# A change to a kernel

A Trainium2 kernel in raw Bass. Each change is traced through the code before it is run; then its result is given, and at the end why.

## The inputs

From the reference program:

~~~python
kernel_name = 'mk_xattn_ffn_d1_seqx_r4_ed9e60'
~~~

The reference program's inputs, by name, type and shape:

~~~text
x: float32 [2, 1024, 256]
ctx_1024: float32 [2, 154, 256]
L0_xattn_Wq: float32 [16, 256, 16]
L0_xattn_bq: float32 [16, 16]
L0_xattn_Wk: float32 [16, 256, 16]
L0_xattn_bk: float32 [16, 16]
L0_xattn_Wv: float32 [16, 256, 16]
L0_xattn_bv: float32 [16, 16]
L0_xattn_Wo: float32 [256, 256]
L0_xattn_bo: float32 [256]
L0_ffn_router_w: float32 [8, 256]
L0_ffn_w1: float32 [8, 1024, 256]
L0_ffn_w2: float32 [8, 256, 1024]
~~~

## The kernel

This version passes the check below. Parts that the changes do not touch are left out, as marked.

~~~python
import math
import numpy as np
import concourse.bass as bass
from concourse import mybir
from contextlib import ExitStack, nullcontext
B, S, D = 2, 1024, 256
KEYS = 154
HEADS, DK = 16, 16
E, HID = 8, 1024
TOK = B * S
P = 128
TILES = TOK // P
# ... lines 13 to 15 left out
GROUPS = HEADS // GH
QUADS = HEADS // 4
PAIRED = HEADS // 2
MACROS = TILES // 2
RING = 4
PAIR = 2 * P
PAIRS = (2 * TOK + E * (PAIR - 1)) // PAIR
SLOTS = 2 * PAIRS
ROW = D + 2
PICKS = 2 * TILES
# ... lines 26 to 30 left out
def xattn_moe_kernel(nc, x, ctxT, wq, bq, wk, bk, wv, bv, wo, bo, rwT, wexp,
                     ident, headmask, before, em8, count, tilecode, lane, out):
    fp32, f32r = mybir.dt.float32, mybir.dt.float32r
    bf16, fp16, i32 = mybir.dt.bfloat16, mybir.dt.float16, mybir.dt.int32
    ALU, ACT, AX = mybir.AluOpType, mybir.ActivationFunctionType, mybir.AxisListType
    rows = nc.dram_tensor("rows", [TOK + P, ROW], fp32).ap()
    qd = nc.dram_tensor("qd", [RING, 2, 32, PAIRED, PAIR], fp32).ap()
    md = nc.dram_tensor("md", [RING, 4 * PAIRED, PAIR], fp32).ap()
    with ExitStack() as ctx:
        def sb(name, shape, dt=fp32):
            return ctx.enter_context(nc.sbuf_tensor(name, shape, dt))
        def sem(name):
            return ctx.enter_context(nc.semaphore(name))
        id_sb = sb("id_sb", [P, P])
        mask_sb = sb("mask_sb", [P, GH])
        before_sb = sb("before_sb", [P, P])
        before_bf = sb("before_bf", [P, P], bf16)
        ones_bf = sb("ones_bf", [P, P], bf16)
        em8_sb = sb("em8_sb", [P, E])
        count_sb = sb("count_sb", [P, P])
        tilecode_sb = sb("tilecode_sb", [P, PICKS])
        lane_sb = sb("lane_sb", [P, 1])
# ... lines 53 to 61 left out
        XS = sb("XS", [P, TILES * D])
        xs = XS[:, :].rearrange("p (t d) -> p t d", t=TILES)
        LG = sb("LG", [P, TILES, E])
        HT = 2 * HJ * PAIR
        KBW = 2 * W1 + 4 * W2 + HT
        KB = sb("KB", [P, KBW], f32r)
        ws1 = KB[:, 0:2 * W1].rearrange("p (s w) -> p s w", s=2)
# ... lines 69 to 73 left out
        KS = kb_part(0, (B, PAIRED, 2 * KEYS), "b p k", b=B, p=PAIRED)
# ... lines 75 to 78 left out
        VP = sb("VP", [P, (B + 2) * 768 + 5 * 4 * P])
# ... lines 80 to 84 left out
        wraw1 = VP[:, 0:2 * W1].rearrange("p (e w) -> p e w", e=2)
# ... lines 86 to 94 left out
        KT = big[:, o2:o2 + GROUPS * B * KEYS].rearrange("p (g n) -> p g n", g=GROUPS)
# ... lines 96 to 111 left out
        OT = sb("OT", [P, GROUPS, PAIR])
        x1 = sb("x1", [P, 2, 2, D])
        st2 = sb("st2", [P, 2, 2, 6])
        mv2 = sb("mv2", [P, 2, 2, 4])
        xn2 = sb("xn2", [P, 2, 2, D])
# ... lines 117 to 147 stand in the diff
        tok_i = sb("tok_i", [P, SLOTS], i32)
# ... lines 149 to 154 stand in the diff
        t_split = sb("t_split", [1, PAIRS], i32)
        XG = big[:, WB:WB + 4 * ROW].rearrange("p (u c) -> p u c", u=4)
        xgT = sb("xgT", [P, 2, 2, KC, PAIR], f32r)
        wrow = sb("wrow", [P, 4, 2, 4])
        gtok = sb("gtok", [P, 4], i32)
# ... lines 160 to 168 left out
        ps_s = [ctx.enter_context(nc.psum_tensor(f"ps_s{u}", [P, 2, 512], fp32)) for u in range(2)]
# ... lines 170 to 175 stand in the diff
            return ps_a if m == 2 else ps_c
        ps_v = [ps_t[1], ps_t[0]]
        ld_k, ld_v, ld_q, ld_w, ld_c, ld_xa, ld_xb, ld_x0, ld_x1 = (sem(n) for n in
            ("ld_k", "ld_v", "ld_q", "ld_w", "ld_c", "ld_xa", "ld_xb", "ld_x0", "ld_x1"))
        zero_made, zero_stored, wts_made, wts_stored = (sem(n) for n in ("zero_made", "zero_stored", "wts_made", "wts_stored"))
        const_made, v_zeroed, kr_zeroed = (sem(n) for n in ("const_made", "v_zeroed", "kr_zeroed"))
# ... lines 182 to 198 left out
        bT_psum, rec_made, heads_made, hT_psum, OT_made = (sem(n) for n in
            ("bT_psum", "rec_made", "heads_made", "hT_psum", "OT_made"))
        xb_made, wo_psum, x1_made = sem("xb_made"), sem("wo_psum"), sem("x1_made")
        x1_stored = [sem(f"x1_stored{u}") for u in range(2)]
        xr_stored = [sem(f"xr_stored{u}") for u in range(2)]
# ... lines 204 to 212 stand in the diff
        xgT_psum, xgT_made, gtok_made, wr1, wrow_made = (sem(n) for n in
            ("xgT_psum", "xgT_made", "gtok_made", "wr1", "wrow_made"))
        up_psum, hid_made, hidT_lo, xgT_hi = (sem(n) for n in
            ("up_psum", "hid_made", "hidT_lo", "xgT_hi"))
        down_psum, low_made, ys_made, added = sem("down_psum"), sem("low_made"), sem("ys_made"), sem("added")
        dve_passed, pool_passed = sem("dve_passed"), sem("pool_passed")
        block = ctx.enter_context(nc.Block())
        def steps(step, last_steps=None):
            for m in range(0, MACROS if last_steps else MACROS + 2):
                step(m, lambda d: 0 <= m + d < MACROS)
            if last_steps:
                last_steps()
        def by_memory(m):
            return m // RING + int(m % RING > 0)
        LAST = MACROS - 1
        def value_bank(m, n):
            return (ps_s[n][:, 0, :] if m == LAST else (ps_a, ps_c)[n][:, :]).rearrange("p (q n) -> p q n", q=2)
        def tiles_of(t, m):
            return t[2 * m * P:(2 * m + 2) * P, :].rearrange("(i p) d -> p i d", p=P)
        PARTS1 = [slice(k * HID + h * (HID // 2), k * HID + (h + 1) * (HID // 2)) for h in range(2) for k in range(KC)]
        NP1 = len(PARTS1)
# ... lines 234 to 247 left out
        def table(t, s):
            return t[0:1, s:s + 1] if isinstance(s, int) else t[0:1, bass.ds(s, 1)]
# ... lines 250 to 257 left out
        def _(sp):
            sp.dma_start(ctx_sb, ctxT.rearrange("(c p) n -> p c n", p=P)).then_inc(ld_k, 16)
            sp.dma_start(wk_sb, wk.rearrange("(c p) n -> p c n", p=P)).then_inc(ld_k, 16)
            sp.dma_start(bk_sb[:, :], bk.rearrange("(g p) -> p g", p=P),
                         allow_slow_non_contiguous=True).then_inc(ld_k, 16)
# ... lines 263 to 273 left out
            def queries(m):
                u = m % RING
                if by_memory(m) > 1:
                    sp.wait_ge(qs_loaded[u], 32 * (by_memory(m) - 1))
                sp.wait_ge(q_lo_made, m + 1)
                for r in range(4):
                    sp.dma_start(qd[u, :, :, 2 * r:2 * r + 2, :].rearrange("s l g n -> l s g n"),
                                 Q2[32 * r:32 * r + 32, m % 2, :, :, :]).then_inc(qd_stored[u], 16)
            def maxima(m):
                u = m % RING
                if m >= RING:
# ... lines 285 to 306 stand in the diff
                if e:
                    sp.wait_ge(w1_loaded, 16 * e)
                sp.dma_start(wraw1[:, e % 2, :], wexp[e, :, 0:W1]).then_inc(w1_loaded, 16)
                if e >= 2:
                    sp.wait_ge(w2_lo, e - 1)
# ... lines 312 to 321 stand in the diff
            for e in range(2, E):
                load_expert(e)
        @block.gpsimd
        def _(pool):
            pool.memset(ones_bf[:, :], 1.0).then_inc(const_made, 1)
# ... lines 327 to 335 left out
            def wait_alone(s, n):
                pool.wait_ge(s, n)
                if not isinstance(n, int):
                    pool.sem_inc(pool_passed, 1)
# ... lines 340 to 397 left out
            def middle_keys(b):
                pool.wait_ge(km_hi, 2 * b + 2)
                for r in range(4):
                    if r:
                        pool.wait_ge(ks_mid, 4 * b + r)
# ... lines 403 to 408 stand in the diff
            rstd(0, mv1, var1_made, rstd1_made)
# ... lines 410 to 421 left out
            def step(m, has):
# ... lines 423 to 438 left out
                    low_queries(m + 4)
# ... lines 440 to 454 stand in the diff
                                        bass.IndirectOffsetOnAxis(gtok[:, n:n + 1], 0)).then_inc(xg_loaded[u % 2], 16)
# ... lines 456 to 470 stand in the diff
            for h in range(2):
# ... lines 472 to 491 left out
        def _(act):
# ... lines 493 to 595 left out
            def last_heads(i):
# ... lines 597 to 603 stand in the diff
                if i == 0:
# ... lines 605 to 612 stand in the diff
                    last_heads(i)
                for i in range(2):
                    last_xn2T(i)
            def step(m, has):
# ... lines 617 to 646 left out
                            high_keys(1, (j - 1) // 2)
# ... lines 648 to 657 stand in the diff
                act.wait_ge(w1_loaded, 16 * e + 16)
                for cols in PARTS1[2 * h:2 * h + 2]:
                    act.activation(ws1[:, 0, cols], raw(wraw1, e, cols), ACT.Copy).then_inc(w1_hi, 1)
            def split_w2(e, par):
                act.wait_ge(w2_loaded, 16 * e + 16)
                dst = ws2[:, par, 0, :] if isinstance(par, int) else ws2[:, bass.ds(par, 1), 0, :].squeeze(1)
# ... lines 664 to 669 stand in the diff
                for b in banks:
# ... lines 671 to 675 left out
                    act.activation(hid[:, b, :], ps_s[b // 2][:, b % 2, :], ACT.Gelu).then_inc(hid_made, 1)
            def scale_low(s, u, h):
                act.wait_ge(down_psum, 2 * s + h + 1)
                act.wait_ge(wrow_made, s + 1)
                if not isinstance(s, int) or s >= 1:
# ... lines 681 to 688 stand in the diff
            to_split = act.value_load(table(t_split, 0), min_val=0, max_val=E * E - 1)
# ... lines 690 to 709 left out
        def _(dve):
            def wait_alone(s, n):
                dve.wait_ge(s, n)
                if not isinstance(n, int):
                    dve.sem_inc(dve_passed, 1)
# ... lines 715 to 790 left out
            def maxima(m, n):
                i, k = n // 4, n % 4
                dve.wait_ge(s_psum, 8 * m + n + 1)
                dve.tensor_reduce(mx[:, i, :, 2 * k:2 * k + 2].rearrange("p a b -> p b a"),
                                  ps_s[n % 2][:, :, 0:2 * KEYS].rearrange("p b (h k) -> p b h k", h=2),
                                  AX.X, ALU.max).then_inc(mx_made, 1)
# ... lines 797 to 806 left out
            def normalise(m, i):
                dve.wait_ge(bT_psum, 2 * m + i + 1)
                turned = (ps_a, ps_c)[i][:, :].rearrange("p (h c) -> p h c", h=HEADS)
                dve.reciprocal(rec[:, i, :], turned[:, :, DK]).then_inc(rec_made, 1)
                dve.wait_ge(rec_made, 2 * m + i + 1)
                if m >= 1:
                    dve.wait_ge(hT_psum, m)
                dve.tensor_tensor(heads[:, i, :, :], turned[:, :, 0:DK],
                                  rec[:, i, :].unsqueeze(2).to_broadcast([P, HEADS, DK]), ALU.mult).then_inc(heads_made, 1)
            def add_residual(m, i):
                u = m % 2
                dve.wait_ge(wo_psum, 2 * m + i + 1)
                dve.wait_ge(xb_made, m + 1)
                if m >= 2:
                    dve.wait_ge(x1_stored[u], 16 * (m // 2))
                    dve.wait_ge(xn2_made, 2 * (m - 1))
                dve.tensor_tensor(x1[:, u, i, :], (ps_a, ps_c)[i][:, 0:D], xs[:, 2 * m + i, :], ALU.add).then_inc(x1_made, 1)
# ... lines 824 to 850 left out
            def last_statistics(i):
                u = LAST % 2
                dve.wait_ge(x1_made, 2 * LAST + i + 1)
                dve.bn_stats(st2[:, u, i, :], x1[:, u, i, :]).then_inc(st2_made, 1)
                dve.wait_ge(st2_made, 2 * LAST + i + 1)
                dve.bn_aggr(mv2[:, u, i, 0:2], st2[:, u, i, :]).then_inc(mv2_made, 1)
                dve.wait_ge(mv2_made, 2 * LAST + i + 1)
                dve.tensor_scalar(mv2[:, u, i, 2:3], mv2[:, u, i, 1:2], EPS, None, ALU.add).then_inc(var2_made, 1)
            def last_norm(i):
                u = LAST % 2
                dve.wait_ge(rstd2_made, LAST + i + 1)
                if i == 0:
                    dve.wait_ge(xn2_made, 2 * LAST)
                    dve.wait_ge(xr_stored[u], 16 * (LAST // 2))
# ... lines 865 to 885 stand in the diff
                        maxima(m + 2, n)
                if has(-2):
                    dve.wait_ge(lg_psum, m - 1)
                    dve.tensor_copy(LG[:, 2 * (m - 2):2 * (m - 2) + 2, :],
                                    ps_t[0][:, 0:2 * E].rearrange("p (i e) -> p i e", i=2)).then_inc(lg_made, 1)
# ... lines 891 to 896 stand in the diff
                    if has(2):
                        maxima(m + 2, n)
# ... lines 899 to 909 left out
                if has(-1):
# ... lines 911 to 934 stand in the diff
                                       r_st[0:1, :].unsqueeze(1).to_broadcast(wide), ALU.is_ge))
                then(dve.tensor_reduce(t_e[:, :], t_cmp[:, :, :], AX.X, ALU.add))
                then(dve.scalar_tensor_tensor(t_sum[:, :], t_e[:, 1:PAIRS + 1], float(E), t_e[:, 0:PAIRS],
# ... lines 938 to 940 left out
                then(dve.tensor_tensor(t_sum[:, :], t_e[:, 1:PAIRS + 1], t_e[:, 0:PAIRS], ALU.subtract))
                then(dve.scalar_tensor_tensor(t_new[:, 1:PAIRS + 1], t_e[:, 1:PAIRS + 1], -1.0, t_sum[:, :],
# ... lines 943 to 995 stand in the diff
                for n in range(2 * h, 2 * h + 2):
                    cols = PARTS1[n]
                    dve.wait_ge(w1_hi, NP1 * e + n + 1)
                    dve.tensor_tensor(ws1[:, 1, cols], raw(wraw1, e, cols), ws1[:, 0, cols].bitcast(fp32),
                                      ALU.subtract).then_inc(w1_lo, 1)
            def split_w2(e, par):
                dve.wait_ge(w2_hi, e + 1)
# ... lines 1003 to 1020 stand in the diff
                dve.wait_ge(xgT_psum, s + 1)
# ... lines 1022 to 1039 left out
            def low_part(s, u, banks):
                for b in banks:
                    js = slice(2 * b, 2 * b + 2)
                    dve.wait_ge(hid_made, 4 * s + b + 1)
# ... lines 1044 to 1049 stand in the diff
                low_part(0, 0, (2 * h, 2 * h + 1))
                with dve.If(to_split > 0):
# ... lines 1052 to 1077 left out
        def _(pe):
# ... lines 1079 to 1227 left out
            def router(m):
                pe.wait_ge(xn2T_made, m + 1)
                for i in range(2):
                    for c in range(KC):
# ... lines 1232 to 1237 stand in the diff
            q_product(0)
# ... lines 1239 to 1262 left out
            for n in range(5, 8):
# ... lines 1264 to 1269 stand in the diff
                xn2_transposes(LAST - 1)
                router(LAST - 1)
# ... lines 1272 to 1278 stand in the diff
                    wo_product(LAST, i)
                for i in range(2):
                    pe.wait_ge(xn2_made, 2 * LAST + i + 1)
# ... lines 1282 to 1293 left out
            def step(m, has):
# ... lines 1295 to 1346 left out
                if has(0):
                    for j in range(7, 10):
                        turned_scores(m, j)
                        if m == LAST and j == 8:
                            value_sums(m, 0)
# ... lines 1352 to 1372 stand in the diff
                    pe.wait_ge(xgT_made, s)
# ... lines 1374 to 1432 left out
def kernel(x, ctx_1024, L0_xattn_Wq, L0_xattn_bq, L0_xattn_Wk, L0_xattn_bk, L0_xattn_Wv, L0_xattn_bv,
# ... lines 1434 to 1465 left out
    for name, a in data.items():
        arrays[f"in_{name}"] = np.ascontiguousarray(a)
        args.append(nc.dram_tensor(f"in_{name}", a.shape, mybir.dt.from_np(a.dtype), kind="ExternalInput").ap())
# ... lines 1469 to 1472 left out
~~~

## The check

Each version is built for the chip and then run in the instruction-level simulator with its race detector on. The run must end, and the outputs must be finite and agree with the reference within bounds. A version can fail by a data race, a semaphore race, a deadlock, NaN or inf, wrong values, a read of memory that it has not written, or a refusal by the build. The simulator fills memory that was never written with NaN and refuses most reads of bytes that still belong to an earlier tile.

## Change 1, to the kernel above

~~~diff
--- before.py
+++ after.py
@@ -117,31 +117,40 @@
         xn2T = sb("xn2T", [P, KC, PAIR])
         zero = sb("zero", [P, ROW])
         wts = sb("wts", [P, TILES, 2])
-        r_a, r_b, r_o1, r_o2, r_ex = (sb(n, [P, TILES, E]) for n in ("r_a", "r_b", "r_o1", "r_o2", "r_ex"))
-        r_m1 = sb("r_m1", [P, TILES])
-        r_m2 = sb("r_m2", [P, TILES])
+        EARLY = TILES - 4
+        PORTIONS = (slice(0, EARLY), slice(EARLY, TILES))
+        r_a, r_b, r_ex, r_left = (sb(n, [P, TILES, E]) for n in ("r_a", "r_b", "r_ex", "r_left"))
+        r_o = sb("r_o", [P, 2, TILES, E])
+        r_m = sb("r_m", [P, 2, TILES])
         r_c = sb("r_c", [P, TILES])
         r_e2 = sb("r_e2", [P, TILES])
         r_s = sb("r_s", [P, TILES])
-        r_pick = sb("r_pick", [P, TILES + 1, E], bf16)
-        r_rank = sb("r_rank", [P, TILES + 1, E])
-        r_i = sb("r_i", [P, E], i32)
-        r_i2 = sb("r_i2", [P, E], i32)
-        r_n = sb("r_n", [P, E])
-        r_p = sb("r_p", [P, 2, 4 + E])
-        r_st = sb("r_st", [P, E])
-        r_base = sb("r_base", [P, E])
+        r_pick = [sb(f"r_pick{n}", [P, (EARLY, TILES - EARLY + 1)[n], E], bf16) for n in range(2)]
+        r_sum = sb("r_sum", [P, E])
+        r_sum_bf = sb("r_sum_bf", [P, E], bf16)
+        r_at = sb("r_at", [P, 2, TILES, E])
+        r_i = sb("r_i", [1, E], i32)
+        r_i2 = sb("r_i2", [1, E], i32)
+        r_n = sb("r_n", [1, E])
+        r_lower = sb("r_lower", [1, E, E])
+        r_l = sb("r_l", [1, E, E])
+        r_st = sb("r_st", [1, E])
         r_pos = sb("r_pos", [P, 2, TILES])
-        pos_i = sb("pos_i", [P, PICKS], i32)
-        slot_i = sb("slot_i", [P, PICKS], i32)
-        slot_f = sb("slot_f", [P, PICKS])
-        lane_f = sb("lane_f", [P, PICKS])
-        o0 = PICKS * P // 2
-        at_lane = XS[:, 0:o0].bitcast(fp16).rearrange("p (n l) -> p n l", n=PICKS)
-        at_slot, coded = (XS[:, o0 + n * PICKS * PAIRS:o0 + (n + 1) * PICKS * PAIRS].bitcast(fp16)
-                          .rearrange("p (n l) -> p n l", n=PICKS) for n in range(2))
+        pos_i = sb("pos_i", [P, 2, TILES], i32)
+        slot_i = sb("slot_i", [P, 2, TILES], i32)
+        slot_f = sb("slot_f", [P, 2, TILES])
+        lane_f = sb("lane_f", [P, 2, TILES])
+        ES = TOK // P
+        at_lane, coded = [], []
+        for part in PORTIONS:
+            n = part.stop - part.start
+            for kind, o0 in ((at_lane, part.start * D), (coded, part.start * D + n * P)):
+                kind.append(XS[:, o0:o0 + n * P].bitcast(fp16).rearrange("p (k t l) -> p k t l", k=2, t=n))
+        slot_1 = sb("slot_1", [P, 2, TILES, ES], fp16)
+        o_code = sb("o_code", [P, 2, TILES, E], fp16)
         lane_1 = sb("lane_1", [P, 2])
-        pick_code = sb("pick_code", [P, PICKS], fp16)
+        pick_code = sb("pick_code", [P, 2, TILES], fp16)
+        code_c = sb("code_c", [P, SLOTS + ES])
         t_k = sb("t_k", [P, SLOTS, 2])
         t_a = sb("t_a", [P, SLOTS])
         t_b = sb("t_b", [P, SLOTS])
@@ -149,6 +158,7 @@
         t_cmp = sb("t_cmp", [1, PAIRS + 1, E])
         t_e = sb("t_e", [1, PAIRS + 1])
         t_sum = sb("t_sum", [1, PAIRS])
+        t_start = sb("t_start", [1, E], i32)
         t_pair = sb("t_pair", [1, PAIRS], i32)
         t_new = sb("t_new", [1, PAIRS + 1])
         t_used = sb("t_used", [1, 1], i32)
@@ -170,6 +180,9 @@
         ps_t = [ctx.enter_context(nc.psum_tensor(f"ps_t{u}", [P, 512], fp32)) for u in range(2)]
         ps_a = ctx.enter_context(nc.psum_tensor("ps_a", [P, 512], fp32))
         ps_c = ctx.enter_context(nc.psum_tensor("ps_c", [P, 512], fp32))
+        rank_banks = (ps_s[0][:, 1, :], ps_s[1][:, 0, :])
+        codes = ps_s[1][:, 1, 0:E * ES]
+        last_heads_banks = (ps_s[0][:, 1, :], ps_s[0][:, 0, :])
         def turned_maxima(m):
             return (ps_a if m < 2 else ps_c)[0:4 * PAIRED, 0:PAIR]
         def query_bank(m):
@@ -204,9 +217,9 @@
         st2_made, mv2_made, var2_made, rstd2_made, xn2_made = (sem(n) for n in ("st2_made", "mv2_made", "var2_made", "rstd2_made", "xn2_made"))
         xn2T_psum, xn2T_made, lg_psum, lg_made = (sem(n) for n in ("xn2T_psum", "xn2T_made", "lg_psum", "lg_made"))
         r_step, r_shift, r_exp, pick_made, rank_psum = (sem(n) for n in ("r_step", "r_shift", "r_exp", "pick_made", "rank_psum"))
-        at_slot_made, at_lane_made, coded_made, codes_psum = (sem(n) for n in
-            ("at_slot_made", "at_lane_made", "coded_made", "codes_psum"))
+        at_lane_made, coded_made, codes_psum = (sem(n) for n in ("at_lane_made", "coded_made", "codes_psum"))
         lane_made, code_made, pairs_made = sem("lane_made"), sem("code_made"), sem("pairs_made")
+        code_zeroed, starts_made, code_moved = sem("code_zeroed"), sem("starts_made"), sem("code_moved")
         w1_loaded, w1_hi, w1_lo = sem("w1_loaded"), sem("w1_hi"), sem("w1_lo")
         w2_loaded, w2_hi, w2_lo = sem("w2_loaded"), sem("w2_hi"), sem("w2_lo")
         xg_loaded = [sem(f"xg_loaded{u}") for u in range(2)]
@@ -285,22 +298,6 @@
                     sp.wait_ge(nm_loaded[u], 16 * (m // RING))
                 sp.wait_ge(nmT_made, m + 1)
                 sp.dma_start(md[u, :, :], nmT[:, :]).then_inc(md_stored[u], 16)
-            queries(1)
-            queries(2)
-            maxima(0)
-            queries(3)
-            def step(m, has):
-                if has(1):
-                    maxima(m + 1)
-                if has(-2):
-                    sp.wait_ge(x1_made, 2 * (m - 1))
-                    sp.dma_start(tiles_of(out, m - 2), x1[:, m % 2, :, :]).then_inc(x1_stored[m % 2], 16)
-                    sp.wait_ge(xn2_made, 2 * (m - 1))
-                    sp.dma_start(tiles_of(rows, m - 2)[:, :, 0:D], xn2[:, m % 2, :, :]).then_inc(xr_stored[m % 2], 16)
-                if has(4):
-                    queries(m + 4)
-            steps(step)
-            sp.wait_ge(bT_psum, TILES)
             def load_expert(e):
                 if e >= 2:
                     sp.wait_ge(w1_lo, NP1 * (e - 1))
@@ -312,10 +309,28 @@
                 if e:
                     sp.wait_ge(w2_loaded, 16 * e)
                 sp.dma_start(wraw2[:, e % 2, :], wexp[e, :, W1:WB]).then_inc(w2_loaded, 16)
-            load_expert(0)
-            sp.wait_ge(wts_made, 1)
-            sp.dma_start(rows[0:TOK, D:D + 2].rearrange("(t p) c -> p t c", p=P), wts[:, :, :],
-                         allow_slow_non_contiguous=True).then_inc(wts_stored, 16)
+            queries(1)
+            queries(2)
+            maxima(0)
+            queries(3)
+            def step(m, has):
+                if has(1):
+                    maxima(m + 1)
+                if m == MACROS + 1:
+                    sp.wait_ge(bT_psum, TILES)
+                    load_expert(0)
+                if has(-2):
+                    sp.wait_ge(x1_made, 2 * (m - 1))
+                    sp.dma_start(tiles_of(out, m - 2), x1[:, m % 2, :, :]).then_inc(x1_stored[m % 2], 16)
+                    sp.wait_ge(xn2_made, 2 * (m - 1))
+                    sp.dma_start(tiles_of(rows, m - 2)[:, :, 0:D], xn2[:, m % 2, :, :]).then_inc(xr_stored[m % 2], 16)
+                if has(4):
+                    queries(m + 4)
+            steps(step)
+            for n, part in enumerate(PORTIONS):
+                sp.wait_ge(wts_made, n + 1)
+                sp.dma_start(rows[part.start * P:part.stop * P, D:D + 2].rearrange("(t p) c -> p t c", p=P),
+                             wts[:, part, :], allow_slow_non_contiguous=True).then_inc(wts_stored, 16)
             load_expert(1)
             for u in range(2):
                 sp.wait_ge(xg_loaded[u], 32)
@@ -403,6 +418,15 @@
                     pool.tensor_copy(KS[32:64, b, 2 * r:2 * r + 2, :].rearrange("p g k -> p (g k)"),
                                      KM[b][32 * r:32 * r + 32, 0, :, :, :].rearrange("p g a k -> p (g a k)")).then_inc(ks_mid, 1)
                 pool.wait_ge(ks_mid, 4 * b + 4)
+            def pick_codes():
+                pool.wait_ge(ld_c, 80)
+                pool.tensor_scalar(lane_1[:, 0:1], lane_sb[:, :], float(TOK + 1), None, ALU.add).then_inc(lane_made, 1)
+                pool.tensor_scalar(lane_1[:, 1:2], lane_sb[:, :], -1.0, -float(3 * TOK + 1), ALU.mult, ALU.add).then_inc(lane_made, 1)
+                pool.memset(code_c[:, :], 0.0).then_inc(code_zeroed, 1)
+                pool.wait_ge(lane_made, 2)
+                for k in range(2):
+                    pool.tensor_scalar(pick_code[:, k, :], tilecode_sb[:, k * TILES:(k + 1) * TILES],
+                                       float(P) * (1 - 2 * k), lane_1[:, k:k + 1], ALU.mult, ALU.add).then_inc(code_made, 1)
             def next_norm1(m):
                 rstd(m, mv1, var1_made, rstd1_made)
                 norm1(m)
@@ -440,15 +464,15 @@
                 if m == 0:
                     pool.wait_ge(q_lo_made, m + 5)
                     middle_keys(1)
+                if m == 4:
+                    pick_codes()
             steps(step)
-            pool.wait_ge(ld_c, 80)
-            pool.tensor_scalar(lane_1[:, 0:1], lane_sb[:, :], float(TOK + 1), None, ALU.add).then_inc(lane_made, 1)
-            pool.tensor_scalar(lane_1[:, 1:2], lane_sb[:, :], -1.0, -float(3 * TOK + 1), ALU.mult, ALU.add).then_inc(lane_made, 1)
-            pool.wait_ge(lane_made, 2)
-            for k in range(2):
-                picks = slice(k * TILES, (k + 1) * TILES)
-                pool.tensor_scalar(pick_code[:, picks], tilecode_sb[:, picks], float(P) * (1 - 2 * k),
-                                   lane_1[:, k:k + 1], ALU.mult, ALU.add).then_inc(code_made, 1)
+            def first_low_w1():
+                for n, cols in enumerate(PARTS1):
+                    pool.wait_ge(w1_hi, n + 1)
+                    pool.tensor_tensor(ws1[:, 1, cols], wraw1[:, 0, cols], ws1[:, 0, cols].bitcast(fp32),
+                                       ALU.subtract).then_inc(w1_lo, 1)
+            first_low_w1()
             def gather(u, h):
                 n = 2 * (u % 2) + h
                 pool.indirect_dma_start(XG[:, n, :], None, rows,
@@ -456,15 +480,15 @@
             pool.wait_ge(zero_stored, 32)
             for u in range(2):
                 pool.wait_ge(xr_stored[u], 16 * MACROS // 2)
-            pool.wait_ge(wts_stored, 16)
-            pool.wait_ge(gtok_made, 1)
+            pool.wait_ge(wts_stored, 32)
             for u in range(2):
+                pool.wait_ge(gtok_made, u + 1)
                 for h in range(2):
                     gather(u, h)
             for u in range(2):
                 pool.wait_ge(x1_stored[u], 16 * MACROS // 2)
             def left_by(s):
-                wait_alone(gtok_made, s + 2)
+                wait_alone(gtok_made, s + 3)
                 wait_alone(xgT_made, s + 1)
                 wait_alone(wrow_made, s + 1)
             left_by(0)
@@ -597,7 +621,7 @@
                 act.wait_ge(hT_psum, LAST + i + 1)
                 if i == 0:
                     act.wait_ge(wo_psum, 2 * LAST)
-                act.activation(OT[:, :, i * P:(i + 1) * P], ps_s[i][:, 1, 0:D].rearrange("p (g n) -> p g n", g=GROUPS),
+                act.activation(OT[:, :, i * P:(i + 1) * P], last_heads_banks[i][:, 0:D].rearrange("p (g n) -> p g n", g=GROUPS),
                                ACT.Copy).then_inc(OT_made, 1)
             def last_xn2T(i):
                 act.wait_ge(xn2T_psum, LAST + i + 1)
@@ -605,8 +629,14 @@
                     act.wait_ge(lg_psum, LAST)
                 act.activation(xn2T[:, :, i * P:(i + 1) * P], ps_t[i][:, 0:D].rearrange("p (c n) -> p c n", c=KC),
                                ACT.Copy).then_inc(xn2T_made, 1)
+            def shares(n):
+                act.wait_ge(r_shift, 2 * n + 1)
+                act.activation(r_ex[:, PORTIONS[n], :], r_a[:, PORTIONS[n], :], ACT.Exp).then_inc(r_exp, 1)
+                act.wait_ge(r_shift, 2 * n + 2)
+                act.activation(r_e2[:, PORTIONS[n]], r_s[:, PORTIONS[n]], ACT.Exp).then_inc(r_exp, 1)
             def last_steps():
                 evac_values(LAST, 0)
+                shares(0)
                 evac_values(LAST, 1)
                 evac_xn2T(LAST - 1)
                 for i in range(2):
@@ -648,10 +678,6 @@
                 if has(2):
                     evac_maxima(m + 2)
             steps(step, last_steps)
-            act.wait_ge(r_shift, 1)
-            act.activation(r_ex[:, :, :], r_a[:, :, :], ACT.Exp).then_inc(r_exp, 1)
-            act.wait_ge(r_shift, 2)
-            act.activation(r_e2[:, :], r_s[:, :], ACT.Exp).then_inc(r_exp, 1)
             def raw(w, e, cols):
                 return w[:, e % 2, cols] if isinstance(e, int) else w[:, bass.ds(e % 2, 1), cols].squeeze(1)
             def split_w1(e, h):
@@ -664,6 +690,7 @@
                 act.activation(dst, raw(wraw2, e, slice(0, W2)), ACT.Copy).then_inc(w2_hi, 1)
             for h in range(2):
                 split_w1(0, h)
+            shares(1)
             def gelu(s, u, banks):
                 if not isinstance(s, int) or s >= 2:
                     act.wait_ge(down_psum, 2 * (s - 1))
@@ -681,8 +708,18 @@
                     act.wait_ge(ys_made, 2 * s + h - 1)
                 act.activation(y_low[:, h, :], ps_t[h][:, D:2 * D], ACT.Copy,
                                scale=wrow[:, u, h, 3:4]).then_inc(low_made, 1)
-            act.wait_ge(wts_made, 1)
+            act.wait_ge(wts_made, 2)
             act.activation(r_e2[:, 0:1], lane_sb[:, :], ACT.Gelu)
+            act.wait_ge(code_zeroed, 1)
+            act.wait_ge(starts_made, 1)
+            starts = [act.value_load(table(t_start, e), min_val=0, max_val=SLOTS - 2) for e in range(E)]
+            act.wait_ge(codes_psum, 1)
+            act.wait_ge(gtok_made, 1)
+            for e in range(E):
+                if e:
+                    act.wait_ge(code_moved, e)
+                act.activation(code_c[:, bass.ds(starts[e], ES)], codes[:, e * ES:(e + 1) * ES],
+                               ACT.Copy).then_inc(code_moved, 1)
             split_w2(0, 0)
             act.wait_ge(pairs_made, 1)
             read_used(act)
@@ -865,21 +902,11 @@
                     dve.wait_ge(xn2T_psum, LAST - 1)
                 dve.tensor_scalar(xn2[:, u, i, :], x1[:, u, i, :], mv2[:, u, i, 0:1], mv2[:, u, i, 3:4],
                                   ALU.subtract, ALU.mult).then_inc(xn2_made, 1)
-            def last_steps():
-                for i in range(2):
-                    normalise(LAST, i)
-                dve.wait_ge(lg_psum, LAST)
-                dve.tensor_copy(LG[:, TILES - 4:TILES - 2, :],
-                                ps_t[0][:, 0:2 * E].rearrange("p (i e) -> p i e", i=2)).then_inc(lg_made, 1)
-                add_residual(LAST, 0)
-                last_statistics(0)
-                add_residual(LAST, 1)
-                last_norm(0)
-                last_statistics(1)
-                last_norm(1)
-                for i in range(2):
-                    dve.wait_ge(lg_psum, LAST + i + 1)
-                    dve.tensor_copy(LG[:, TILES - 2 + i, :], ps_t[i][:, 0:E]).then_inc(lg_made, 1)
+            done = [0]
+            def then(ins):
+                done[0] += 1
+                ins.then_inc(r_step, 1)
+                dve.wait_ge(r_step, done[0])
             def step(m, has):
                 if has(2):
                     for n in range(3):
@@ -891,6 +918,10 @@
                 if has(-1):
                     for i in range(2):
                         normalise(m - 1, i)
+                if m == LAST:
+                    ranked_consts()
+                    choose(0)
+                    early_sum()
                 for n in range(3, 5):
                     if m == 0:
                         masked_keys(1, n - 3)
@@ -911,24 +942,66 @@
                     for i in range(2):
                         add_residual(m - 1, i)
                     statistics2(m - 1)
-            steps(step, last_steps)
-            done = [0]
-            def then(ins):
-                done[0] += 1
-                ins.then_inc(r_step, 1)
-                dve.wait_ge(r_step, done[0])
-            wide = [P, TILES, E]
-            bc_t = lambda a: a.unsqueeze(2).to_broadcast(wide)
-            bc_e = lambda a: a.unsqueeze(1).to_broadcast(wide)
-            dve.wait_ge(lg_made, MACROS + 1)
-            dve.wait_ge(ld_c, 80)
-            then(dve.tensor_copy(before_bf[:, :], before_sb[:, :]))
-            def top(src, m, o):
-                then(dve.tensor_reduce(m, src, AX.X, ALU.max))
-                then(dve.tensor_tensor(r_b[:, :, :], src, bc_t(m), ALU.is_ge))
-                then(dve.tensor_tensor(r_b[:, :, :], r_b[:, :, :], bc_e(em8_sb[:, :]), ALU.mult))
-                then(dve.tensor_reduce(r_c[:, :], r_b[:, :, :], AX.X, ALU.min))
-                then(dve.tensor_tensor(o, bc_e(em8_sb[:, :]), bc_t(r_c[:, :]), ALU.is_equal))
+            def choose(n):
+                part = PORTIONS[n]
+                lg = LG[:, part, :]
+                wide = [P, part.stop - part.start, E]
+                bc_t = lambda a: a.unsqueeze(2).to_broadcast(wide)
+                bc_e = lambda a: a.unsqueeze(1).to_broadcast(wide)
+                def top(src, k):
+                    then(dve.tensor_reduce(r_m[:, k, part], src, AX.X, ALU.max))
+                    then(dve.tensor_tensor(r_b[:, part, :], src, bc_t(r_m[:, k, part]), ALU.is_ge))
+                    then(dve.tensor_tensor(r_b[:, part, :], r_b[:, part, :], bc_e(em8_sb[:, :]), ALU.mult))
+                    then(dve.tensor_reduce(r_c[:, part], r_b[:, part, :], AX.X, ALU.min))
+                    then(dve.tensor_tensor(r_o[:, k, part, :], bc_e(em8_sb[:, :]), bc_t(r_c[:, part]), ALU.is_equal))
+                dve.wait_ge(lg_made, (MACROS - 2, MACROS + 1)[n])
+                dve.wait_ge(ld_c, 80)
+                top(lg, 0)
+                dve.tensor_tensor(r_a[:, part, :], lg, bc_t(r_m[:, 0, part]), ALU.subtract).then_inc(r_shift, 1)
+                then(dve.scalar_tensor_tensor(r_left[:, part, :], r_o[:, 0, part, :], -3e38, lg, ALU.mult, ALU.add))
+                top(r_left[:, part, :], 1)
+                dve.tensor_tensor(r_s[:, part], r_m[:, 1, part], r_m[:, 0, part], ALU.subtract).then_inc(r_shift, 1)
+                dve.tensor_tensor(r_pick[n][:, 0:part.stop - part.start, :], r_o[:, 0, part, :], r_o[:, 1, part, :],
+                                  ALU.add).then_inc(pick_made, 1)
+            def weights(n):
+                part = PORTIONS[n]
+                dve.wait_ge(r_exp, 2 * n + 2)
+                then(dve.tensor_reduce(r_c[:, part], r_ex[:, part, :], AX.X, ALU.add))
+                then(dve.reciprocal(wts[:, part, 0], r_c[:, part]))
+                dve.tensor_tensor(wts[:, part, 1], r_e2[:, part], wts[:, part, 0], ALU.mult).then_inc(wts_made, 1)
+            def places(n):
+                part = PORTIONS[n]
+                size = part.stop - part.start
+                both = [P, 2, size, E]
+                dve.wait_ge(rank_psum, n + 1)
+                rank = rank_banks[n][:, 0:size * E].rearrange("p (t e) -> p t e", e=E)
+                then(dve.tensor_tensor(r_at[:, :, part, :], rank.unsqueeze(1).to_broadcast(both), r_o[:, :, part, :], ALU.mult))
+                then(dve.tensor_reduce(r_pos[:, :, part], r_at[:, :, part, :], AX.X, ALU.add))
+                then(dve.tensor_copy(pos_i[:, :, part], r_pos[:, :, part]))
+                then(dve.tensor_scalar(slot_i[:, :, part], pos_i[:, :, part], 7, None, ALU.logical_shift_right))
+                then(dve.tensor_scalar(slot_f[:, :, part], slot_i[:, :, part], 0.0, None, ALU.max))
+                then(dve.scalar_tensor_tensor(lane_f[:, :, part], slot_f[:, :, part], -float(P), r_pos[:, :, part],
+                                              ALU.mult, ALU.add))
+            def lanes_of(n, k):
+                part = PORTIONS[n]
+                wide = [P, part.stop - part.start, P]
+                dve.tensor_tensor(at_lane[n][:, k, :, :], count_sb[:, :].unsqueeze(1).to_broadcast(wide),
+                                  lane_f[:, k, part].unsqueeze(2).to_broadcast(wide), ALU.is_equal).then_inc(at_lane_made, 1)
+            def slots_of(n):
+                part = PORTIONS[n]
+                size = part.stop - part.start
+                dve.wait_ge(code_made, 2)
+                then(dve.tensor_tensor(o_code[:, :, part, :], r_o[:, :, part, :],
+                                       pick_code[:, :, part].unsqueeze(3).to_broadcast([P, 2, size, E]), ALU.mult))
+                then(dve.tensor_tensor(slot_1[:, :, part, :],
+                                       count_sb[:, 0:ES].unsqueeze(1).unsqueeze(1).to_broadcast([P, 2, size, ES]),
+                                       slot_f[:, :, part].unsqueeze(3).to_broadcast([P, 2, size, ES]), ALU.is_equal))
+            def codes_of(n, k):
+                part = PORTIONS[n]
+                wide = [P, part.stop - part.start, E, ES]
+                dve.tensor_tensor(coded[n][:, k, :, :].rearrange("p t (e s) -> p t e s", s=ES),
+                                  o_code[:, k, part, :].unsqueeze(3).to_broadcast(wide),
+                                  slot_1[:, k, part, :].unsqueeze(2).to_broadcast(wide), ALU.mult).then_inc(coded_made, 1)
             def first_tables():
                 wide = [1, PAIRS + 1, E]
                 then(dve.tensor_tensor(t_cmp[:, :, :], count_sb[0:1, 0:PAIRS + 1].unsqueeze(2).to_broadcast(wide),
@@ -943,53 +1016,74 @@
                                               ALU.add, ALU.mult))
                 then(dve.scalar_tensor_tensor(t_split[:, :], t_new[:, 0:PAIRS], float(E), t_new[:, 1:PAIRS + 1],
                                               ALU.mult, ALU.add))
-            top(LG[:, :, :], r_m1[:, :], r_o1[:, :, :])
-            dve.tensor_tensor(r_a[:, :, :], LG[:, :, :], bc_t(r_m1[:, :]), ALU.subtract).then_inc(r_shift, 1)
-            then(dve.scalar_tensor_tensor(r_rank[:, 0:TILES, :], r_o1[:, :, :], -3e38, LG[:, :, :], ALU.mult, ALU.add))
-            top(r_rank[:, 0:TILES, :], r_m2[:, :], r_o2[:, :, :])
-            dve.tensor_tensor(r_s[:, :], r_m2[:, :], r_m1[:, :], ALU.subtract).then_inc(r_shift, 1)
-            then(dve.memset(r_pick[:, TILES, :], 0.0))
-            dve.tensor_tensor(r_pick[:, 0:TILES, :], r_o1[:, :, :], r_o2[:, :, :], ALU.add).then_inc(pick_made, 1)
-            dve.wait_ge(r_exp, 2)
-            then(dve.tensor_reduce(r_c[:, :], r_ex[:, :, :], AX.X, ALU.add))
-            then(dve.reciprocal(wts[:, :, 0], r_c[:, :]))
-            dve.tensor_tensor(wts[:, :, 1], r_e2[:, :], wts[:, :, 0], ALU.mult).then_inc(wts_made, 1)
-            dve.wait_ge(rank_psum, 1)
-            then(dve.tensor_copy(r_rank[:, :, :], ps_a[:, 0:(TILES + 1) * E].rearrange("p (t e) -> p t e", e=E)))
-            then(dve.tensor_scalar(r_i[:, :], r_rank[:, TILES, :], float(PAIR - 1), None, ALU.add))
-            then(dve.tensor_scalar(r_i2[:, :], r_i[:, :], 8, None, ALU.logical_shift_right))
-            then(dve.tensor_scalar(r_n[:, :], r_i2[:, :], 1.0, None, ALU.max))
-            then(dve.memset(r_p[:, :, :], 0.0))
-            then(dve.tensor_copy(r_p[:, 0, 4:4 + E], r_n[:, :]))
-            for n, d in enumerate((1, 2, 4)):
-                then(dve.tensor_tensor(r_p[:, 1 - n % 2, 4:4 + E], r_p[:, n % 2, 4:4 + E],
-                                       r_p[:, n % 2, 4 - d:4 + E - d], ALU.add))
-            then(dve.tensor_tensor(r_st[:, :], r_p[:, 1, 4:4 + E], r_n[:, :], ALU.subtract))
-            then(dve.tensor_scalar(r_base[:, :], r_st[:, :], float(PAIR), None, ALU.mult))
-            then(dve.tensor_tensor(r_a[:, :, :], r_rank[:, 0:TILES, :], bc_e(r_base[:, :]), ALU.add))
-            for k, o in ((0, r_o1), (1, r_o2)):
-                then(dve.tensor_tensor(r_b[:, :, :], r_a[:, :, :], o[:, :, :], ALU.mult))
-                then(dve.tensor_reduce(r_pos[:, k, :], r_b[:, :, :], AX.X, ALU.add))
-            then(dve.tensor_copy(pos_i[:, :], r_pos[:, :, :].rearrange("p k t -> p (k t)")))
-            then(dve.tensor_scalar(slot_i[:, :], pos_i[:, :], 7, None, ALU.logical_shift_right))
-            then(dve.tensor_scalar(slot_f[:, :], slot_i[:, :], 0.0, None, ALU.max))
-            dve.tensor_tensor(at_slot[:, :, :], count_sb[:, 0:SLOTS].unsqueeze(1).to_broadcast([P, PICKS, SLOTS]),
-                              slot_f[:, :].unsqueeze(2).to_broadcast([P, PICKS, SLOTS]),
-                              ALU.is_equal).then_inc(at_slot_made, 1)
-            dve.wait_ge(code_made, 2)
-            dve.wait_ge(at_slot_made, 1)
-            dve.tensor_tensor(coded[:, :, :], at_slot[:, :, :],
-                              pick_code[:, :].unsqueeze(2).to_broadcast([P, PICKS, SLOTS]),
-                              ALU.mult).then_inc(coded_made, 1)
-            then(dve.scalar_tensor_tensor(lane_f[:, :], slot_f[:, :], -float(P),
-                                          r_pos[:, :, :].rearrange("p k t -> p (k t)"), ALU.mult, ALU.add))
-            for k in range(4):
-                picks = slice(8 * k, 8 * k + 8)
-                dve.tensor_tensor(at_lane[:, picks, :], count_sb[:, :].unsqueeze(1).to_broadcast([P, 8, P]),
-                                  lane_f[:, picks].unsqueeze(2).to_broadcast([P, 8, P]),
-                                  ALU.is_equal).then_inc(at_lane_made, 1)
+            def ranked_consts():
+                lower = [1, E, E]
+                dve.wait_ge(ld_c, 80)
+                then(dve.tensor_copy(before_bf[:, :], before_sb[:, :]))
+                then(dve.tensor_tensor(r_lower[:, :, :], count_sb[0:1, 0:E].unsqueeze(2).to_broadcast(lower),
+                                       count_sb[0:1, 0:E].unsqueeze(1).to_broadcast(lower), ALU.is_gt))
+                then(dve.memset(r_pick[1][:, TILES - EARLY, :], 0.0))
+            def early_sum():
+                dve.wait_ge(pick_made, 1)
+                then(dve.tensor_reduce(r_sum[:, :], r_pick[0][:, :, :].rearrange("p t e -> p e t"), AX.X, ALU.add))
+                then(dve.tensor_copy(r_sum_bf[:, :], r_sum[:, :]))
+            def starts():
+                then(dve.tensor_scalar(r_i[:, :], rank_banks[1][0:1, (TILES - EARLY) * E:(TILES - EARLY + 1) * E],
+                                       float(PAIR - 1), None, ALU.add))
+                then(dve.tensor_scalar(r_i2[:, :], r_i[:, :], 8, None, ALU.logical_shift_right))
+                then(dve.tensor_scalar(r_n[:, :], r_i2[:, :], 1.0, None, ALU.max))
+                then(dve.tensor_tensor(r_l[:, :, :], r_lower[:, :, :], r_n[:, :].unsqueeze(1).to_broadcast([1, E, E]), ALU.mult))
+                then(dve.tensor_reduce(r_st[:, :], r_l[:, :, :], AX.X, ALU.add))
+                dve.tensor_scalar(t_start[:, :], r_st[:, :], 2.0, None, ALU.mult).then_inc(starts_made, 1)
+            def last_steps():
+                places(0)
+                for k in range(2):
+                    lanes_of(0, k)
+                slots_of(0)
+                for i in range(2):
+                    normalise(LAST, i)
+                dve.wait_ge(lg_psum, LAST)
+                dve.tensor_copy(LG[:, TILES - 4:TILES - 2, :],
+                                ps_t[0][:, 0:2 * E].rearrange("p (i e) -> p i e", i=2)).then_inc(lg_made, 1)
+                codes_of(0, 0)
+                add_residual(LAST, 0)
+                last_statistics(0)
+                add_residual(LAST, 1)
+                last_norm(0)
+                last_statistics(1)
+                last_norm(1)
+                weights(0)
+                for i in range(2):
+                    dve.wait_ge(lg_psum, LAST + i + 1)
+                    dve.tensor_copy(LG[:, TILES - 2 + i, :], ps_t[i][:, 0:E]).then_inc(lg_made, 1)
+                    if i == 0:
+                        codes_of(0, 1)
+            steps(step, last_steps)
+            choose(1)
+            weights(1)
+            places(1)
+            for k in range(2):
+                lanes_of(1, k)
+            slots_of(1)
+            for k in range(2):
+                codes_of(1, k)
+            starts()
+            def decoded(code, cols):
+                then(dve.tensor_scalar(t_a[:, cols], code, -1.0, None, ALU.mult))
+                then(dve.tensor_tensor(t_a[:, cols], code, t_a[:, cols], ALU.max))
+                then(dve.tensor_scalar(t_b[:, cols], code, 0.0, lane_1[:, 0:1], ALU.is_equal, ALU.mult))
+            dve.wait_ge(codes_psum, 1)
+            decoded(codes[:, 0:2], slice(0, 2))
+            dve.scalar_tensor_tensor(gtok[:, 0:2], t_a[:, 0:2], -1.0, t_b[:, 0:2], ALU.add, ALU.add).then_inc(gtok_made, 1)
             first_tables()
-            dve.tensor_copy(t_used[:, :], r_p[0:1, 1, 3 + E:4 + E]).then_inc(pairs_made, 1)
+            dve.tensor_tensor(t_used[:, :], r_st[:, E - 1:E], r_n[:, E - 1:E], ALU.add).then_inc(pairs_made, 1)
+            dve.wait_ge(code_moved, E)
+            code = code_c[:, 0:SLOTS]
+            decoded(code, slice(0, SLOTS))
+            dve.scalar_tensor_tensor(gtok[:, 2:4], t_a[:, 2:4], -1.0, t_b[:, 2:4], ALU.add, ALU.add).then_inc(gtok_made, 1)
+            then(dve.scalar_tensor_tensor(tok_i[:, :], t_a[:, :], -1.0, t_b[:, :], ALU.add, ALU.add))
+            then(dve.tensor_scalar(t_k[:, :, 0], code, 0.0, None, ALU.is_gt))
+            then(dve.tensor_scalar(t_k[:, :, 1], code, 0.0, None, ALU.is_lt))
             def raw(w, e, cols):
                 return w[:, e % 2, cols] if isinstance(e, int) else w[:, bass.ds(e % 2, 1), cols].squeeze(1)
             def split_w1(e, h):
@@ -1003,18 +1097,6 @@
                 hi, lo = (ws2[:, par, k, :] if isinstance(par, int) else ws2[:, bass.ds(par, 1), k, :].squeeze(1)
                           for k in range(2))
                 dve.tensor_tensor(lo, raw(wraw2, e, slice(0, W2)), hi.bitcast(fp32), ALU.subtract).then_inc(w2_lo, 1)
-            dve.wait_ge(codes_psum, 1)
-            code = ps_a[:, 0:SLOTS]
-            then(dve.tensor_scalar(t_a[:, :], code, -1.0, None, ALU.mult))
-            then(dve.tensor_tensor(t_a[:, :], code, t_a[:, :], ALU.max))
-            then(dve.tensor_scalar(t_b[:, :], code, 0.0, lane_1[:, 0:1], ALU.is_equal, ALU.mult))
-            dve.scalar_tensor_tensor(gtok[:, :], t_a[:, 0:4], -1.0, t_b[:, 0:4], ALU.add, ALU.add).then_inc(gtok_made, 1)
-            then(dve.scalar_tensor_tensor(tok_i[:, :], t_a[:, :], -1.0, t_b[:, :], ALU.add, ALU.add))
-            then(dve.tensor_scalar(t_k[:, :, 0], code, 0.0, None, ALU.is_gt))
-            then(dve.tensor_scalar(t_k[:, :, 1], code, 0.0, None, ALU.is_lt))
-            for h in range(2):
-                split_w1(0, h)
-            split_w2(0, 0)
             def columns(a, s):
                 return a[:, 2 * s:2 * s + 2] if isinstance(s, int) else a[:, bass.ds(2 * s, 2)]
             def take_rows(s, u, more):
@@ -1044,6 +1126,7 @@
                     dve.tensor_tensor(hidT[u % 2][:, 1, js, :], hid[:, b, :].rearrange("p (j n) -> p j n", j=2),
                                       hidT[u % 2][:, 0, js, :].bitcast(fp32), ALU.subtract).then_inc(hidT_lo, 1)
             take_rows(0, 0, True)
+            split_w2(0, 0)
             read_used(dve)
             to_split = dve.value_load(table(t_split, 0), min_val=0, max_val=E * E - 1)
             for h in range(2):
@@ -1232,6 +1315,31 @@
                         last = mm(ps_t[0][:, i * E:(i + 1) * E], xn2T[:, c, i * P:(i + 1) * P], rw_sb[:, c, :],
                                   start=c == 0, stop=c == KC - 1)
                 last.then_inc(lg_psum, 1)
+            def ranks(n):
+                size = PORTIONS[n].stop - PORTIONS[n].start
+                picks = r_pick[n]
+                pe.wait_ge(pick_made, n + 1)
+                pe.wait_ge(const_made, 2)
+                total = size + n
+                cols = rank_banks[n][:, 0:total * E].rearrange("p (t e) -> p t e", e=E)
+                mm(cols, before_bf[:, :], picks[:, :, :], start=True, stop=True)
+                if n:
+                    mm(cols, ones_bf[:, :], r_sum_bf[:, :].unsqueeze(1).to_broadcast([P, total, E]),
+                       start=False, stop=True, skip_group_check=True)
+                for t in range(total - 1):
+                    last = mm(cols[:, t + 1:total, :], ones_bf[:, :],
+                              picks[:, t:t + 1, :].to_broadcast([P, total - 1 - t, E]),
+                              start=False, stop=True, skip_group_check=True)
+                last.then_inc(rank_psum, 1)
+            def codes_by_expert(n, k):
+                size = PORTIONS[n].stop - PORTIONS[n].start
+                pe.wait_ge(at_lane_made, 2 * n + k + 1)
+                pe.wait_ge(coded_made, 2 * n + k + 1)
+                for t in range(size):
+                    last = mm(codes, at_lane[n][:, k, t, :], coded[n][:, k, t, :],
+                              start=n + k + t == 0, stop=n + k == 2 and t == size - 1, skip_group_check=True)
+                if n + k == 2:
+                    last.then_inc(codes_psum, 1)
             pe.wait_ge(ld_id, 16)
             xn_transposes(0)
             pe.wait_ge(ld_q, 16)
@@ -1264,6 +1372,7 @@
                 scores(1, n)
             maxima_transposes(1)
             def last_steps():
+                ranks(0)
                 value_sums(LAST, 1)
                 for i in range(2):
                     back_transposes(LAST, i)
@@ -1272,7 +1381,7 @@
                 for i in range(2):
                     pe.wait_ge(heads_made, 2 * LAST + i + 1)
                     for g in range(GROUPS):
-                        last = pe.transpose(ps_s[i][:, 1, g * P:(g + 1) * P],
+                        last = pe.transpose(last_heads_banks[i][:, g * P:(g + 1) * P],
                                             heads[:, i, g * GH:(g + 1) * GH, :].rearrange("p h c -> p (h c)"), id_sb[:, :])
                     last.then_inc(hT_psum, 1)
                 for i in range(2):
@@ -1352,21 +1461,11 @@
                 if has(2):
                     maxima_transposes(m + 2)
             steps(step, last_steps)
-            pe.wait_ge(pick_made, 1)
-            pe.wait_ge(const_made, 2)
-            cols = ps_a[:, 0:(TILES + 1) * E].rearrange("p (t e) -> p t e", e=E)
-            mm(cols, before_bf[:, :], r_pick[:, :, :], start=True, stop=True)
-            for t in range(TILES):
-                last = mm(cols[:, t + 1:TILES + 1, :], ones_bf[:, :],
-                          r_pick[:, t:t + 1, :].to_broadcast([P, TILES - t, E]),
-                          start=False, stop=True, skip_group_check=True)
-            last.then_inc(rank_psum, 1)
-            pe.wait_ge(coded_made, 1)
-            for n in range(PICKS):
-                if n % 8 == 0:
-                    pe.wait_ge(at_lane_made, n // 8 + 1)
-                last = mm(ps_a[:, 0:SLOTS], at_lane[:, n, :], coded[:, n, :], start=n == 0, stop=n == PICKS - 1)
-            last.then_inc(codes_psum, 1)
+            for k in range(2):
+                codes_by_expert(0, k)
+            ranks(1)
+            for k in range(2):
+                codes_by_expert(1, k)
             def row_transposes(s, u):
                 pe.wait_ge(xg_loaded[u % 2], 32 * (s // 2) + 32)
                 if not isinstance(s, int) or s >= 1:
~~~

### Trace

1. Hunks in order.
 - SBUF: new `r_o`, `r_m`, two `r_pick`, `r_sum(_bf)`, `r_at`, `r_lower`, `r_l`, `slot_1`, `o_code`, `code_c`, `t_start`; `at_lane`/`coded` carved from XS per portion.
 - PSUM names: `rank_banks` = ps_s[0] bank 1 and ps_s[1] bank 0, `codes` = ps_s[1] bank 1, `last_heads_banks` = ps_s[0] banks 1 and 0.
 - Semaphores: `at_slot_made` gone; `code_zeroed`, `starts_made`, `code_moved` new.
 - SP: `load_expert(0)` moves into step 9; two wts stores.
 - Pool: `pick_codes` at m == 4, `first_low_w1`, gathers per gtok half, `left_by` waits s + 3.
 - ACT: `shares(n)`, `last_heads_banks`, eight dynamic copies into `code_c`.
 - DVE: routing split into two portions, expert 0's `split_w1` calls removed and its `split_w2(0, 0)` moved after `take_rows(0, 0, True)`.
 - PE: `ranks(n)`, `codes_by_expert(n, k)`.

2. Portions. TILES = 16, MACROS = 8, LAST = 7, EARLY = 12. `choose(0)` waits `lg_made` 6. The copies at m = 2..7 give 1..6 and fill tiles 0..11, and the one for m = 7 precedes `choose(0)` in that step. `choose(1)` waits 9: six, one for tiles 12-13, two for 14 and 15. The counts agree.

3. Ranks. n = 0: total 12, `before_bf` product over 96 columns, then t = 0..10 adds picks[t] to later tiles. n = 1: total 5, `r_pick[1]` has 5 rows, row 4 zeroed by `memset(r_pick[1][:, TILES - EARLY, :])`. `r_sum_bf` adds the early counts everywhere; t = 0..3 follow. Column block 4 is the total per expert, read at 32:40 by `starts()`. Counts up to 12 are exact in bf16. `r_sum_bf`, `before_bf` and the zero row are all finished by `then` before the `pick_made` increment PE waits on.

4. Does `ranks(0)` hit a bank still being read? It writes ps_s[0] bank 1 at the start of PE's last steps. The printed DVE readers are `maxima(m + 2, n)`, last at m = 5, and `pick_made` 1 comes from DVE in step 7, later in its FIFO. Where `turned_scores` lands is left out; the passing code already puts LAST's values in ps_s[0] bank 0, but that proves nothing for bank 1.
 Next use of the bank: heads transposes wait `heads_made` 15, which DVE issues after `places(0)` has read the rank. `last_heads_banks[1]` is LAST's value bank 0; `heads_made` 16 follows the back transposes of evacuated values. No overlap remains there.

5. Codes group. `start` is true only at n = k = t = 0; `stop` at n = 1, k = 1, t = 3. The Trainium skill's PSUM page says a first matmul clears bits over its whole bank; `ranks(1)` starts in ps_s[1] bank 0, the open codes group is in bank 1. The partial sum survives.

6. XS aliasing. Portion 0 takes fp32 columns 0..1535 and 1536..3071, tiles 0..11. `add_residual(6)` ended in step 7, and it waited `xb_made` 7, so the pool is past those tiles. Portion 1 takes 3072..4095 after both LAST residuals (`x1_made` waited in `last_statistics`). PE reads of each half stay live in untouched columns. Sizes: 2·12·128 fp16 = 1536 words, and E·ES = 8·16 = 128.

7. Slots. ES = 16, and an expert has at most 2048 picks, so rank >> 7 is 0..15. `r_lower[i][j]` = i > j, hence `r_st` is the exclusive prefix and `t_start` = 2·`r_st`. PAIRS = 6136 // 256 = 23, SLOTS = 46. Starts up to 44 reach column 60 of 62. Each ACT copy writes 16 columns; trailing zeros of expert e are overwritten by e + 1, ordered by `act.wait_ge(code_moved, e)`. The zeroing is ordered by `code_zeroed`. Expert 0 starts at 0, so `codes[:, 0:2]` are slots 0 and 1. Products stay within fp16's exact integers for a decoded |code| up to 2048; the contents of `tilecode` are not printed, but the [k, t] order is the old one.

8. DVE and ACT on the codes bank: DVE's reads finish before `gtok_made` 1, which ACT waits on before copying. Does PE's up product reuse ps_s[1] bank 1 too early? DVE takes rows only after `code_moved` 8 and ACT's later work follows its copies, so operands for that product come after both readers; its exact waits are left out.

9. `w1_lo` now has pool increments for e = 0 and DVE increments later. Can a wait for 4 be met by a mixture? DVE's e = 1 subtraction needs `w1_hi` 5, an ACT overwrite of ws1 high that should follow PE's product with expert 0, itself needing the low half. ACT's guard is not printed. SP's expert 2 load waits `w1_lo` 4, so wraw1 slot 0 is not overwritten under the pool. Pool operands are SBUF only, and `w1_hi` carries the load's completion.

10. `load_expert(0)` in step 9: previously `xn2_made` 16 also preceded it; now only `bT_psum` 16 does. wraw1 is in VP, whose attention data is finished by the back transposes. wraw2's place is left out; nothing printed puts a later-read tile there. Deadlock? `bT_psum` 16 needs values and `ranks(0)`, which needs `choose(0)`; LAST's residual needs `x1_stored[1]` 48, stored by SP at step 7. No cycle.

11. ACT writes ws1 high before `shares(1)`. KB 0..4095 lies inside KS (4928 words), last read by score products, before `xn2T_psum` 9, which ACT waited. `shares(1)` waits `r_shift` 3 and 4; `weights(1)` waits `r_exp` 4. The dummy Gelu on `r_e2` comes after `wts_made` 2.

12. Tail order. DVE: gtok 1, tables, `pairs_made`, `code_moved` 8, gtok 2, then `take_rows(0)` to 3. ACT: starts, codes, gtok 1, copies, `split_w2`, pairs. Pool: w1_hi 4, wts_stored 32 (two DMAs, only the full sum waited), gtok 1 and 2, then 3. DVE's `split_w2(0, 0)` after `take_rows(0)` depends on nothing that depends on it earlier. `t_used` = `r_st[7]` + `r_n[7]`, the old inclusive total.

13. Same-engine reads: chained DVE operations use `then`; `r_pick[0]` is covered by `pick_made` 1. Access patterns have at most three free dimensions. One PSUM input per DVE instruction. Growth is about 3.2 KiB per partition; the whole total cannot be formed.

14. Weighing. No fault follows from the printed lines. Riskiest new access: `ranks(0)` into ps_s[0] bank 1, closed by `pick_made` before and `heads_made` after. Lesser doubts: the earlier wraw2 load over hidden aliases, and space. The forecast is a pass.

Verdict before the run: it passes the check (chance of passing: 77 in 100).

### Result

The version failed with a semaphore race.

~~~text
SemaphoreRace: DVE (I-4204) increments semaphore 210:w1_lo from 4 to 5 and is not ordered after SP (I-170)'s wait for it >= 4, which can be met by Pool (I-419) (incremented it to 3), Pool (I-421) (incremented it to 4) and also by Pool (I-419) (incremented it to 3) and this update: on hardware the wait may pass after either.
~~~

## Trying a fix

SP's wait for 4 on `w1_lo` is `load_expert(2)`: `NP1 * (e - 1)` = 4. Change 1's `first_low_w1()` makes Pool raise the count 1 to 4, while DVE's `split_w1` for expert 1 raises it from 4 to 5. Pool's third increment and DVE's one could then pass the wait with Pool's fourth outstanding, and SP would reload wraw1 slot 0 under that subtraction. Step 9 asked about the mixture but relied on ACT's unprinted guard. DVE waits only for `w1_hi` 5; that guard likely follows a product over expert 0's first half, which needs Pool's first two increments only. A repair can put DVE's first increment after Pool's fourth. One DVE wait for `NP1` does so; a wait inside `split_w1` would repeat per expert. No other printed semaphore gained a second producing engine.

~~~diff
--- before.py
+++ after.py
@@ -1126,4 +1126,5 @@
                     dve.tensor_tensor(hidT[u % 2][:, 1, js, :], hid[:, b, :].rearrange("p (j n) -> p j n", j=2),
                                       hidT[u % 2][:, 0, js, :].bitcast(fp32), ALU.subtract).then_inc(hidT_lo, 1)
+            dve.wait_ge(w1_lo, NP1)
             take_rows(0, 0, True)
             split_w2(0, 0)
~~~

DVE can increment `w1_lo` only after its own wait for 4, thus after all four Pool increments that SP's wait counts; later DVE increments follow in order, so waits up to 4 and waits for 8 are both safe. No cycle: Pool needs only `w1_hi` 4, issued by ACT before `shares(1)`, and runs before the gathers that `take_rows` needs. No space is added. A hidden data race in the new tail remains the main risk. Chance of passing: 85 in 100.

The patched version passed the check.

The run confirms the repair in the simulator; the patched version was not run on a chip. The patch cures the fault: every DVE increment of `w1_lo` now follows Pool's four. It gives up the overlap of `take_rows(0, 0, True)` with any of Pool's subtractions still unfinished. A Pool wait for `NP1` before the gathers should give the same order. That ACT's guard covers only the first half was a guess at left-out lines.

## Why change 1 failed

The rule: an increment that a wait for at least a count did not count, and that could help meet the wait in place of one it counted, is safe only if it is ordered after the wait, or after the increments that the wait counted. It comes from the race detector's own condition. Before the change, the removed `split_w1(0, h)` calls put the increments for experts 0 and 1 on DVE in program order, which supplied the second form.

ACT's guard and PE's wait are not printed, so harm on a chip is unclear.

The trace in hindsight. Step 9 asked the right question, "Can a wait for 4 be met by a mixture?", and closed it with an overwrite that "should follow PE's product with expert 0", while noting that "ACT's guard is not printed". An order behind the product's first half would not be an order behind all four of Pool's increments.

Step 9's remark that SP's wait keeps slot 0 safe under the pool fails for the same reason: it takes the count to be Pool's alone. Step 12 checked what `split_w2(0, 0)` depends on, but not whether DVE had joined Pool before its next `w1_lo` increment. The gathers that lead to `take_rows(0)` stand behind `first_low_w1()` in Pool's program, but no printed Pool wait holds them for its last subtraction to finish. Step 14 then left `w1_lo` out of its doubts and named `ranks(0)` the riskiest new access.

To carry over. When a change moves the first increments of a counting semaphore to another engine, look for waits that order the old engine's next increment after them, or after the threshold wait itself. If the printed lines show neither, the threshold wait stays open.
